# A change to a kernel

A Trainium2 kernel in raw Bass. Each change is traced through the code before it is run; then its result is given, and at the end why.

## The inputs

From the reference program:

~~~python
kernel_name = 'mk_vit_tower_d1_tok_img256_r4_731083'
~~~

The reference program's inputs, by name, type and shape:

~~~text
x: float32 [64, 1, 224, 224]
L0_tok_weight: float32 [1600, 64]
L0_tok_bias: float32 [64]
L0_attn_w_qkv: float32 [192, 64]
L0_attn_b_qkv: float32 [192]
L0_attn_w_proj: float32 [64, 64]
L0_attn_b_proj: float32 [64]
L0_attn_scale: float32 []
L0_attn_riem_scale: float32 []
L0_attn_grassman_scale: float32 []
L0_attn_bn_gamma: float32 [24]
L0_attn_bn_beta: float32 [24]
L0_attn_bn_mean: float32 [24]
L0_attn_bn_var: float32 [24]
L0_attn_conv_w: float32 [8, 24]
L0_attn_conv_b: float32 [8]
L0_ffn_router_w1: float32 [64, 32]
L0_ffn_router_b1: float32 [32]
L0_ffn_router_w2: float32 [32, 6]
L0_ffn_router_b2: float32 [6]
L0_ffn_expert_w1: float32 [6, 64, 64]
L0_ffn_expert_b1: float32 [6, 64]
L0_ffn_expert_w2: float32 [6, 64, 64]
L0_ffn_expert_b2: float32 [6, 64]
L0_ffn_expert_w3: float32 [6, 64, 64]
L0_ffn_expert_b3: float32 [6, 64]
~~~

## The kernel

This version passes the check below. Parts that the changes do not touch are left out, as marked.

~~~python
from contextlib import ExitStack
import concourse.bass as bass
from concourse import mybir
B, IMG = 64, 224
PH, PW, SH, SW = 64, 25, 64, 12
NH = (IMG - PH) // SH + 1
NW = (IMG - PW) // SW + 1
N = NH * NW
C, H = 64, 8
D = C // H
E, RH = 6, 32
EPS = 1e-5
PAIRS = B // 2
COLS = PAIRS * N
GROUPS = 4
GP = PAIRS // GROUPS
GN = GP * N
NC4 = 4
NI = 8
QB = (N + NI - 1) // NI
HI = H * NI
QM = (QB + 1) * NI
XW = SW * (NW - 1) + PW
SP = GP // 2
SN = SP * N
STEPS = 2 * GROUPS
STRIPS = SP * NH
PER = NW + 2
RAWS, ROWS = 3, 2
XG = STRIPS * PER * SW
HS = STRIPS // 2
EN = HS * NW
BG = 2 * XG
DVE_PHASES = (8, 8, 8, 8, 8, 8, 8, 8)
GRAM_BANKS = [7, 6] * 8
SELECT_BANK, COLUMN_BANK, KEY_BANKS = (0, 6), (1, 7), ((0, 1), (6, 7))
WO = (PW + 1) // 2
TOK = WO * C
TT = 2 * N
VW = H * 4 * D
BESIDE = 10
LATE, LATE_AT = 9, 11
T2 = PAIRS // 2
BP = PAIRS // 2
BT = T2 // 2
EW = 2 * E
ROUTE_LOGITS = 3
ROUTE_TOP = ROUTE_LOGITS + 3 + 3 * (E - 1) + 2
ROUTE_ALL = ROUTE_TOP + 5
# ... lines 50 to 59 left out
COL, NCOLS = _columns()
VEC = {n: i for i, n in enumerate(
# ... lines 62 to 64 left out
def vit_tower_kernel(nc, x, wpack, out):
    f32 = mybir.dt.float32
    f32r = mybir.dt.float32r
    ALU = mybir.AluOpType
    ACT = mybir.ActivationFunctionType
    AX = mybir.AxisListType.X
    ds = bass.ds
    with ExitStack() as ctx:
        def sb(name, shape, dtype=f32):
            return ctx.enter_context(nc.sbuf_tensor(name, shape, dtype))
        PS = ctx.enter_context(nc.psum_tensor("banks", [128, 8 * 512], f32))
        bank = [PS[:, 512 * i:512 * (i + 1)] for i in range(8)]
        def bank_pair(i, rows, n):
            return PS[0:rows, 512 * i:512 * (i + 2)].rearrange("p (r c) -> p r c", r=2)[:, :, 0:n]
        W = sb("weights", [128, NCOLS - TOK])
        taps = sb("taps", [128, 2 * TOK])
        def w(name, rows=128):
            a, b = COL[name]
            return W[0:rows, a - TOK:b - TOK]
        def tap(u, r):
            a = (0 if u % 2 == r else TOK) + (u // 2) * C
            return taps[64 * r:64 * r + 64, a:a + C]
        def vec(name, rows=128, n=1):
            a = COL["vec"][0] - TOK + VEC[name]
            return W[0:rows, a:a + n]
# ... lines 90 to 94 left out
        KBD = sb("kbd", [128, PAIRS * 2 * N])
        VBD = sb("vbd", [128, PAIRS * VW])
# ... lines 97 to 118 left out
        wdram = [nc.dram_tensor(f"weight_rows_{g}_dram", (EW, GN), f32, kind="Internal").ap() for g in range(GROUPS)]
# ... lines 120 to 123 left out
        def raw(e):
            return pixels_sb[0][:, (e % RAWS) * XG:(e % RAWS + 1) * XG]
        def phases(g):
            return pixels_sb[1][:, (g % ROWS) * BG:(g % ROWS + 1) * BG].rearrange("p (u s k c) -> p u s k c", u=SW, s=2, k=2)
        at = [0]
        def part(b, n):
            a = at[0]
            at[0] += n
            assert at[0] <= (RAWS * XG, ROWS * BG)[b], at[0]
            return pixels_sb[b][:, a:a + n]
# ... lines 134 to 159 left out
        NR = 2 * E * BT
# ... lines 161 to 163 left out
        S = {n: ctx.enter_context(nc.semaphore(n)) for n in """
# ... lines 165 to 172 left out
            rh_mm rh_done lg_mm lg_done lt_mm route route_exp wt_mm wt_done
            swapped l1 h1_done l2 h2a_done h2b_act h2b_dve wrows_out wsp_in0 wsp_in1 scaled third outt_done out_tr tiles_out stored
            """.split()}
        block = ctx.enter_context(nc.Block())
        outf = out[:, :, :].rearrange("b n c -> (b n) c")
        def gcols(g):
            return slice(g * GN, (g + 1) * GN)
        SHARED = 8
        def output_bank(g):
            return bank[(5, 5, 6, 7)[g]]
        def slot(buf, g):
            return buf[:, (g % 2) * GN:(g % 2 + 1) * GN]
# ... lines 185 to 192 left out
        def norm_parts(buf, g, tag=""):
            a = (GROUPS * (tag == "2") + g) * 8
            return buf[:, a:a + 8]
# ... lines 196 to 244 left out
        def _(pool):
# ... lines 246 to 262 left out
            def inverse_std(g, tag=""):
                pool.wait_ge(S[f"eps{tag}_s"], g + 1)
                pool.tensor_tensor(norm_parts(rstd, g, tag), norm_parts(var_eps, g, tag), minus_half[0:TT, 0:8],
                                   ALU.pow).then_inc(S[f"pow{tag}_s"], 1)
                pool.wait_ge(S[f"pow{tag}_s"], g + 1)
# ... lines 268 to 276 left out
            def keys(b):
                for g in (2 * b, 2 * b + 1):
                    pool.wait_ge(S["k_done"], g + 1)
                    pool.tensor_copy(kbd[:, g * GP:(g + 1) * GP, 0, :],
                                     k_sb[:, gcols(g)].rearrange("p (a n) -> p a n", n=N)).then_inc(S["kbd_k"], 1)
# ... lines 282 to 291 left out
            def second_products():
                pool.wait_ge(S["sel_cp"], 1)
                pool.wait_ge(S["z_mm"], 1)
                J = D // 2
# ... lines 296 to 357 left out
        def steady(step, lo, hi):
            for s in range(lo, hi):
                step(s, s % 2, True)
        @block.scalar
        def _(act):
            def squares_ln(g):
                act.wait_ge(S["cen_mm"], g + 1)
                if g >= 2:
                    act.wait_ge(S["var_mm"], g - 1)
                nc.scalar.activation(slot(sq, g), bank[2][:, 0:GN], ACT.Square).then_inc(S["sq_done"], 1)
            def squares_ln2(g):
                act.wait_ge(S["xc2_done"], g + 1)
                if g >= 2:
                    act.wait_ge(S["var2_mm"], g - 1)
                nc.scalar.activation(slot(sq, g), slot(xc, g), ACT.Square).then_inc(S["sq2_done"], 1)
            def center(g):
                if g >= 2:
                    act.wait_ge(S["xn_done"], g - 1)
                nc.scalar.activation(slot(xc, g), bank[2][:, 0:GN], ACT.Copy).then_inc(S["xc_done"], 1)
            def load_table(i, function):
                nc.scalar.activation(spare[:, i:i + 1], minus_half[:, 0:1], function, scale=-1.0).then_inc(S["table"], 1)
            def pivot_roots(b):
                act.wait_ge(S["pivots"], b + 1)
                nc.scalar.activation(small[:, 32:64], small[:, 0:32], ACT.Sqrt).then_inc(S["qr_pow"], 1)
            def act_copy(dst, src):
                return nc.scalar.activation(dst, src, ACT.Copy)
            def sort(e):
                to_phases(act, act_copy, e, DVE_PHASES[e], SW, "sort_a")
# ... lines 386 to 395 left out
            def queries(g):
                act.wait_ge(S["q_mm"], g + 1)
                nc.scalar.activation(q_sb[:, gcols(g)], bank[4][:, 0:GN], ACT.Identity,
                                     bias=vec("bq")).then_inc(S["q_done"], 1)
            def keys(g):
                act.wait_ge(S["k_mm"], g + 1)
                nc.scalar.activation(k_sb[:, gcols(g)], bank[5][:, 0:GN], ACT.Identity,
                                     bias=vec("bk")).then_inc(S["k_done"], 1)
# ... lines 404 to 411 left out
            def qk_tokens(t):
                act.wait_ge(S["tok_tr"], t + 1)
                if t >= 2:
                    act.wait_ge(S["gram_mm"], t - 1)
                nc.scalar.activation(qk_tok[t % 2], bank[4 + t % 2][0:N, :], ACT.Copy).then_inc(S["qk_tok_done"], 1)
            def grass_keys(b):
                for g in (2 * b, 2 * b + 1):
                    act.wait_ge(S["kp_mm"], g + 1)
                    nc.scalar.activation(kbd[:, g * GP:(g + 1) * GP, 1, :],
                                         bank[KEY_BANKS[b][g % 2]][:, 0:GN].rearrange("p (a n) -> p a n", n=N),
                                         ACT.Copy).then_inc(S["kp_done"], 1)
# ... lines 423 to 464 left out
            keys(3)
            qk_tokens(12)
            qk_tokens(13)
            grass_keys(0)
            qk_tokens(14)
            qk_tokens(15)
            def squares(s, u, wait):
                if wait:
                    act.wait_ge(S["mix"], s - 1)
                act.wait_ge(S["dots"], s + 1)
                src = bank_pair(0, 128, 8 * N)
                e = er[u][:, 0:8 * N].rearrange("p (g c n) -> p g c n", g=2, n=N)
                r = er[u][:, 8 * N:24 * N].rearrange("p (g c) -> p g c", g=2)
                nc.scalar.activation(e, src.rearrange("p g (c k n) -> p g c k n", k=2, n=N)[:, :, :, 0, :],
                                     ACT.Copy).then_inc(S["sq3"], 1)
                nc.scalar.activation(r, src, ACT.Square).then_inc(S["sq3"], 1)
            def exponentials(s, u, wait):
                act.wait_ge(S["sub_s"], s + 1)
                if wait:
                    act.wait_ge(S["tr_s"], s - 1)
                dst = pr[u][:, :].rearrange("p (c g n) -> p (c g) n", g=2, n=64)[:, :, 0:N]
                nc.scalar.activation(dst, tb[u].rearrange("p (a n) -> p a n", n=N),
                                     ACT.Exp).then_inc(S["exp_s"], 1)
            def keys_out(s, u, wait):
                act.wait_ge(S["tr_s"], s + 1)
                if wait:
                    act.wait_ge(S["av_s"], s - 1)
                nc.scalar.activation(pts[u][0:64 + N, :].rearrange("p (h x i) -> p x h i", h=H, i=NI)[:, 0:QB],
                                     bank[4][0:64 + N, 0:QB * HI].rearrange("p (x h i) -> p x h i", x=QB, h=H),
                                     ACT.Copy).then_inc(S["pt_s"], 1)
            def values_out(s):
                act.wait_ge(S["av_s"], s + 1)
                nc.scalar.activation(stash[:, s * 2 * N:(s + 1) * 2 * N].rearrange("p (k n) -> p k n", k=2),
                                     bank[5][:, 0:128].rearrange("p (k n) -> p k n", k=2)[:, :, 0:N], ACT.Copy).then_inc(S["stash_s"], 1)
            def step(s, u, steady=False):
                if steady or 3 <= s < PAIRS + 3:
                    keys_out(s - 3, 1 - u, steady or s >= 5)
                if steady or 2 <= s < PAIRS + 2:
                    exponentials(s - 2, u, steady or s >= 4)
                if steady or s < PAIRS:
                    squares(s, u, steady or s >= 2)
                if 3 <= s < LATE + 3:
                    values_out(s - 3)
            def swap_halves():
                act.wait_ge(S["w_late"], 16)
                b2 = W[:, COL["vec"][0] - TOK + VEC["b2_0"]:COL["vec"][0] - TOK + VEC["b2_0"] + 3]
                for half in range(2):
                    r, other = slice(64 * half, 64 * half + 64), slice(64 * (1 - half), 64 * (1 - half) + 64)
                    nc.scalar.activation(w3s[r, :], w("w3")[other, :], ACT.Copy).then_inc(S["swapped"], 1)
                    nc.scalar.activation(b2s[r, :], b2[other, :], ACT.Copy).then_inc(S["swapped"], 1)
                act.wait_ge(S["swapped"], 4)
            def projection_weights():
                act.wait_ge(S["wproj_mm"], 1)
                nc.scalar.activation(wproj[:, :], bank[6][:, 0:128], ACT.Copy).then_inc(S["wproj_done"], 1)
                nc.scalar.activation(bproj[:, :], bank[6][:, 128:129], ACT.Identity, bias=vec("bproj")).then_inc(S["wproj_done"], 1)
            def router_hidden(b):
                for g in (2 * b, 2 * b + 1):
                    act.wait_ge(S["rh_mm"], g + 1)
                    nc.scalar.activation(slot(rh, g)[0:2 * RH], bank[6 + g % 2][0:2 * RH, 0:GN], ACT.Relu,
                                         bias=vec("br1", 2 * RH)).then_inc(S["rh_done"], 1)
            def router_logits(b):
                for g in (2 * b, 2 * b + 1):
                    act.wait_ge(S["lg_mm"], g + 1)
                    if g >= 2:
                        act.wait_ge(S["lt_mm"], 1)
                    nc.scalar.activation(slot(lg, g)[0:2 * E], bank[6 + g % 2][0:2 * E, 0:GN], ACT.Identity,
                                         bias=vec("br2", 2 * E)).then_inc(S["lg_done"], 1)
            def router_exp(b, k):
                act.wait_ge(S["route"], b * ROUTE_ALL + (ROUTE_LOGITS, ROUTE_TOP)[k])
                nc.scalar.activation(rt[(1, 5)[k]][0:TT, :], rt[(0, 4)[k]][0:TT, :], ACT.Exp).then_inc(S["route_exp"], 1)
            def weights_out(b):
                for g in (2 * b, 2 * b + 1):
                    act.wait_ge(S["wt_mm"], g + 1)
                    if g >= 2:
                        act.wait_ge(S["third"], 3 * (g - 1))
                        act.wait_ge(S["wrows_out"], 32)
                    nc.scalar.activation(slot(wt, g), bank[6 + g % 2][0:EW, 0:GN], ACT.Copy).then_inc(S["wt_done"], 1)
            def hidden_first(m):
                act.wait_ge(S["l1"], m + 1)
                if m >= 2:
                    act.wait_ge(S["l2"], m - 1)
                nc.scalar.activation(h1[m % 2].rearrange("p (i n) -> p i n", i=2), bank_pair(0, 128, GN), ACT.Relu,
                                     bias=vec(f"b1_{m % 3}")).then_inc(S["h1_done"], 1)
            def hidden_second(m):
                g, j = divmod(m, 3)
                act.wait_ge(S["l2"], m + 1)
                if g >= 2:
                    act.wait_ge(S["third"], 3 * (g - 1))
                lo, hi = slice(0, 64), slice(64, 128)
                a, b = h2[2 * (g % 2)], h2[2 * (g % 2) + 1]
                cols = slice(j * GN, (j + 1) * GN)
                nc.scalar.activation(a[lo, cols], bank[2][lo, 0:GN], ACT.Relu, bias=vec(f"b2_{j}")[lo]).then_inc(S["h2a_done"], 1)
                nc.scalar.activation(a[hi, cols], bank[3][hi, 0:GN], ACT.Relu, bias=vec(f"b2_{j}")[hi]).then_inc(S["h2a_done"], 1)
                if m < SHARED:
                    nc.scalar.activation(b[hi, cols], bank[2][hi, 0:GN], ACT.Relu, bias=b2s[hi, j:j + 1]).then_inc(S["h2b_act"], 1)
            def tiles_out(g):
                act.wait_ge(S["out_tr"], g + 1)
                nc.scalar.activation(osb[0:TT, g * 8 * C:(g + 1) * 8 * C], output_bank(g)[0:TT, 0:8 * C],
                                     ACT.Copy).then_inc(S["tiles_out"], 1)
            for s in range(6):
                step(s, s % 2)
                if s == 4:
                    pivot_roots(1)
            steady(step, 6, 8)
            value_tokens(2)
            steady(step, 8, 9)
            value_tokens(3)
            steady(step, 9, 11)
            act.wait_ge(S["sel_mm"], 2)
            nc.scalar.activation(iqk, bank[6][:, 0:256], ACT.Copy).then_inc(S["sel_cp"], 1)
            steady(step, 11, 13)
            act.wait_ge(S["z_mm"], 2)
            nc.scalar.activation(zcols, bank[7][:, 0:D * BP], ACT.Copy).then_inc(S["z_cp"], 1)
            steady(step, 13, 15)
            grass_keys(1)
            steady(step, 15, 18)
            swap_halves()
            projection_weights()
            steady(step, 18, 20)
            for s in range(20, PAIRS + 3):
                step(s, s % 2)
                if s == 21:
                    squares_ln2(0)
                    squares_ln2(1)
                elif s == 26:
                    router_hidden(0)
                elif s == 27:
                    router_logits(0)
                elif s == 28:
                    router_exp(0, 0)
                elif s == 30:
                    router_exp(0, 1)
                elif s == 32:
                    weights_out(0)
            hidden_first(0)
            hidden_second(0)
            hidden_first(1)
            hidden_second(1)
            squares_ln2(2)
            squares_ln2(3)
            hidden_first(2)
            hidden_second(2)
            hidden_first(3)
            hidden_second(3)
            router_hidden(1)
            router_logits(1)
            hidden_first(4)
            hidden_second(4)
            router_exp(1, 0)
            hidden_first(5)
            tiles_out(0)
            hidden_second(5)
            hidden_first(6)
            router_exp(1, 1)
            hidden_second(6)
            hidden_first(7)
            hidden_second(7)
            hidden_first(8)
            weights_out(1)
            tiles_out(1)
            for m in range(8, 12):
                hidden_second(m)
                if m < 11:
                    hidden_first(m + 1)
            tiles_out(2)
            tiles_out(3)
        @block.vector
        def _(dve):
            count = {}
            def link(ins, name):
                count[name] = count.get(name, 0) + 1
                ins.then_inc(S[name], 1)
                dve.wait_ge(S[name], count[name])
            def sort(e):
                to_phases(dve, nc.vector.tensor_copy, e, 0, DVE_PHASES[e], "sort_v")
            def center2(g):
                dve.wait_ge(S["cen2_mm"], g + 1)
                if g >= 2:
                    dve.wait_ge(S["xn2_done"], g - 1)
                nc.vector.tensor_copy(slot(xc, g), bank[6 + g % 2][:, 0:GN]).then_inc(S["xc2_done"], 1)
            def variance_eps(g, var_bank, tag=""):
                dve.wait_ge(S[f"var{tag}_mm"], g + 1)
                nc.vector.tensor_scalar(norm_parts(var_eps, g, tag), bank[var_bank][0:TT, 500:508], EPS, None,
                                        ALU.add).then_inc(S[f"eps{tag}_s"], 1)
            def scale_ln(g):
                dve.wait_ge(S["bc_mm"], g + 1)
                dve.wait_ge(S["xc_done"], g + 1)
                nc.vector.tensor_tensor(n_sb[:, gcols(g)], slot(xc, g), bank[3][:, 0:GN], ALU.mult).then_inc(S["xn_done"], 1)
            def scale_ln2(g):
                dve.wait_ge(S["bc2_mm"], g + 1)
                dve.wait_ge(S["xc2_done"], g + 1)
                nc.vector.tensor_tensor(q_sb[:, gcols(g)], slot(xc, g), bank[6 + g % 2][:, 0:GN], ALU.mult)\
                    .then_inc(S["xn2_done"], 1)
            def keys(g):
                dve.wait_ge(S["k_mm"], g + 1)
                nc.vector.tensor_scalar(k_sb[:, gcols(g)], bank[5][:, 0:GN], vec("bk"), None, ALU.add).then_inc(S["k_done"], 1)
            def gram_blocks(t):
                dve.wait_ge(S["gram_mm"], t + 1)
                if t >= 2:
                    dve.wait_ge(S["cgram_done"], t - 1)
                if t == BT:
                    dve.wait_ge(S["g_mm"], 1)
                gm = gmask[t % 2].rearrange("p (a h d) -> p a h d", a=4, h=H)
                nc.vector.tensor_tensor(gm, bank[GRAM_BANKS[t]][:, 0:4 * C].rearrange("p (a h d) -> p a h d", a=4, d=D),
                                        w("headmask").unsqueeze(1).unsqueeze(3).to_broadcast([128, 4, H, D]),
                                        ALU.mult).then_inc(S["gmask_done"], 1)
                dve.wait_ge(S["gmask_done"], t + 1)
                nc.vector.tensor_reduce(cgram.rearrange("p (d a) -> p a d", d=D)[:, 4 * (t % BT):4 * (t % BT) + 4, :],
                                        gm.rearrange("p a h d -> p a d h"), AX, ALU.add).then_inc(S["cgram_done"], 1)
            A = aug.rearrange("p (h d c) -> p h d c", h=4, d=D)
            rc = small[:, 64:68]
            lrow = small[:, 68:96].rearrange("p (h i) -> p h i", h=4)
            u_ = small[:, 96:128].rearrange("p (h d) -> p h d", h=4)
            npv = small[:, 128:132]
            nrc = small[:, 132:136]
            lc = small[:, 136:164].rearrange("p (h i) -> p h i", h=4)
            sg = small[:, 164:196]
            def qr_load(b):
                if b == 0:
                    dve.wait_ge(S["w_rest"], 16)
                    dve.wait_ge(S["sort_v"], STEPS)
                    dve.wait_ge(S["sort_a"], STEPS)
                nc.vector.tensor_copy(A[:, :, :, 2 * D:3 * D],
                                      w("eye8").rearrange("p (d c) -> p d c", d=D).unsqueeze(1)
                                      .to_broadcast([128, 4, D, D])).then_inc(S["aug_done"], 1)
                dve.wait_ge(S["atop_mm"], b + 1)
                nc.vector.tensor_copy(A[:, :, :, D:2 * D],
                                      bank[2 + 4 * b][:, 0:256].rearrange("p (n h d) -> p h d n", n=D, h=4)).then_inc(S["aug_done"], 1)
                dve.wait_ge(S["g_mm"], b + 1)
                nc.vector.tensor_copy(A[:, :, :, 0:D],
                                      bank[3 + 4 * b][:, 0:256].rearrange("p (n h d) -> p h d n", n=D, h=4)).then_inc(S["aug_done"], 1)
                dve.wait_ge(S["aug_done"], 3 * (b + 1))
            def eliminate(j):
                m = D - 1 - j
                link(nc.vector.reciprocal(rc, A[:, :, j, j]), "elim")
                link(nc.vector.tensor_tensor(lrow[:, :, 0:m], A[:, :, j, j + 1:D],
                                             rc.unsqueeze(2).to_broadcast([128, 4, m]), ALU.mult), "elim")
                tmp = etmp[:, 0:4 * m * 16].rearrange("p (h i c) -> p h i c", h=4, i=m)
# ... lines 703 to 706 left out
            def qr_pivots(b):
                diag = aug.rearrange("p (h r) -> p h r", h=4)[:, :, 0:D * 3 * D:3 * D + 1]
                piv = small[:, 0:32].rearrange("p (h d) -> p h d", h=4)
                nc.vector.tensor_copy(piv, diag).then_inc(S["pivots"], 1)
            def qr_scale(b):
                dve.wait_ge(S["qr_pow"], b + 1)
                link(nc.vector.reciprocal(small[:, 32:64], small[:, 32:64]), "elim")
                rs = small[:, 32:64].rearrange("p (h d) -> p h d", h=4)
                both = A[:, :, :, D:3 * D]
                link(nc.vector.tensor_tensor(both, both, rs.unsqueeze(3).to_broadcast([128, 4, D, 2 * D]), ALU.mult), "elim")
# ... lines 717 to 731 left out
            def signed_inverse(b):
                link(nc.vector.tensor_scalar(sg, small[:, 96:128], 1.0, None, ALU.add), "lu")
                if b == 1:
                    dve.wait_ge(S["sel_mm"], 1)
                nc.vector.tensor_tensor(linv.rearrange("p (h j c) -> p h j c", h=4, j=D), A[:, :, :, 2 * D:3 * D],
                                        sg.rearrange("p (h d) -> p h d", h=4).unsqueeze(3).to_broadcast([128, 4, D, D]),
                                        ALU.mult).then_inc(S["linv_done"], 1)
            def q_times_k(b):
                dve.wait_ge(S["sel_mm"], b + 1)
                J = D // 2
# ... lines 742 to 839 left out
            def normalise(s, u):
                dve.wait_ge(S["av_s"], s + 1)
                nc.vector.reciprocal(rsum[u], bank[5][:, 64:64 + N]).then_inc(S["rsum_s"], 1)
                dve.wait_ge(S["rsum_s"], s - LATE + 1)
                nc.vector.tensor_tensor(n_sb[:, ds(s * N, N)], bank[5][:, 0:N], rsum[u], ALU.mult).then_inc(S["on_s"], 1)
            def normalise_late(s):
                dve.wait_ge(S["stash_s"], s + 1)
                num, den = stash[:, s * 2 * N:(s * 2 + 1) * N], stash[:, (s * 2 + 1) * N:(s + 1) * 2 * N]
                nc.vector.reciprocal(den, den).then_inc(S["late_sum"], 1)
                dve.wait_ge(S["late_sum"], s + 1)
                nc.vector.tensor_tensor(n_sb[:, s * N:(s + 1) * N], num, den, ALU.mult).then_inc(S["late_s"], 1)
            def step(s, u, steady=False, between=None):
                if between is not None:
                    between()
                if steady or 1 <= s < PAIRS + 1:
                    row_max(s - 1, 1 - u, steady or s >= 3)
                if LATE + 3 <= s < PAIRS + 3:
                    normalise(s - 3, 1 - u)
                if LATE_AT <= s < LATE_AT + LATE:
                    normalise_late(s - LATE_AT)
            def hidden_second(m):
                g, j = divmod(m, 3)
                dve.wait_ge(S["l2"], m + 1)
                if g >= 2:
                    dve.wait_ge(S["third"], 3 * (g - 1))
                dve.wait_ge(S["swapped"], 4)
                for r, at in ((slice(0, 64), 3), (slice(64, 128), 2))[0:1 if m < SHARED else 2]:
                    nc.vector.tensor_scalar(h2[2 * (g % 2) + 1][r, j * GN:(j + 1) * GN], bank[at][r, 0:GN],
                                            b2s[r, j:j + 1], 0.0, ALU.add, ALU.max).then_inc(S["h2b_dve"], 1)
            def residual(b):
                for g in (2 * b, 2 * b + 1):
                    dve.wait_ge(S["proj_mm"], g + 1)
                    nc.vector.scalar_tensor_tensor(k_sb[:, gcols(g)], bank[6 + g % 2][:, 0:GN], bproj[:, :],
                                                   h_sb[:, gcols(g)], ALU.add, ALU.add).then_inc(S["h_attn"], 1)
            def v3(a):
                return a[0:TT, :].rearrange("p (t e) -> p t e", e=E)
            def bc(a):
                return a[0:TT, :].unsqueeze(2).to_broadcast([TT, 2 * BT, E])
            def link_r(ins):
                link(ins, "route")
            pv, rank, ge = v3(rt[2]), v3(rt[3]), v3(rt[6])
            def route_logits(b):
                lt = bank[6][0:TT, 0:NR].rearrange("p (t e) -> p t e", e=E)
                dve.wait_ge(S["lt_mm"], b + 1)
                if b == 1:
                    dve.wait_ge(S["wt_mm"], 2)
                link_r(nc.vector.reduce_max(r1[0][0:TT, :], lt, AX))
                link_r(nc.vector.tensor_tensor(v3(rt[0]), lt, bc(r1[0]), ALU.subtract))
                link_r(nc.vector.memset(rt[3][0:TT, :], 0.0))
                assert count["route"] == b * ROUTE_ALL + ROUTE_LOGITS
            def route_rank(b, part):
                if part == 1:
                    return route_top(b)
                dve.wait_ge(S["route_exp"], 2 * b + 1)
                link_r(nc.vector.reduce_sum(r1[1][0:TT, :], v3(rt[1]), AX))
                link_r(nc.vector.reciprocal(r1[1][0:TT, :], r1[1][0:TT, :]))
                link_r(nc.vector.tensor_tensor(v3(rt[2]), v3(rt[1]), bc(r1[1]), ALU.mult))
                rank_shifts(1, 3)
            def rank_shifts(lo, hi):
                for s in range(lo, hi):
                    link_r(nc.vector.tensor_tensor(ge[:, :, s:E], pv[:, :, 0:E - s], pv[:, :, s:E], ALU.is_ge))
                    link_r(nc.vector.tensor_tensor(rank[:, :, s:E], rank[:, :, s:E], ge[:, :, s:E], ALU.add))
                    link_r(nc.vector.scalar_tensor_tensor(rank[:, :, 0:E - s], rank[:, :, 0:E - s], 1.0,
                                                          ge[:, :, s:E], ALU.add, ALU.subtract))
            def route_top(b):
                rank_shifts(3, E)
                link_r(nc.vector.reduce_max(r1[2][0:TT, :], pv, AX))
                link_r(nc.vector.tensor_tensor(v3(rt[4]), pv, bc(r1[2]), ALU.subtract))
                assert count["route"] == b * ROUTE_ALL + ROUTE_TOP
            def route_weights(b):
                link_r(nc.vector.tensor_scalar(rt[3][0:TT, :], rt[3][0:TT, :], 2.0, None, ALU.is_lt))
                dve.wait_ge(S["route_exp"], 2 * b + 2)
                link_r(nc.vector.tensor_tensor(rt[6][0:TT, :], rt[5][0:TT, :], rt[3][0:TT, :], ALU.mult))
                link_r(nc.vector.reduce_sum(r1[3][0:TT, :], v3(rt[6]), AX))
                link_r(nc.vector.reciprocal(r1[0][0:TT, :], r1[3][0:TT, :]))
                link_r(nc.vector.tensor_tensor(v3(rt[0]), v3(rt[6]), bc(r1[0]), ALU.mult))
                assert count["route"] == (b + 1) * ROUTE_ALL
            def scale(m, half):
                g, j = divmod(m, 3)
                dve.wait_ge(S[f"wsp_in{g % 2}"], 64 * (g // 2 + 1))
                if half == 0:
                    dve.wait_ge(S["h2a_done"], 2 * m + 2)
                else:
                    dve.wait_ge(S["h2b_act"], min(m + 1, SHARED))
                    dve.wait_ge(S["h2b_dve"], m + 1 + max(0, m + 1 - SHARED))
                a = h2[2 * (g % 2) + half][:, j * GN:(j + 1) * GN]
                nc.vector.tensor_tensor(a, a, wsp[g % 2][:, (3 * half + j) * GN:(3 * half + j + 1) * GN], ALU.mult)\
                    .then_inc(S["scaled"], 1)
            def add_residual(g):
                dve.wait_ge(S["third"], 3 * (g + 1))
                if g >= 2:
                    dve.wait_ge(S["out_tr"], g - 1)
                nc.vector.tensor_tensor(outt[g % 2], output_bank(g)[:, 0:GN], k_sb[:, gcols(g)], ALU.add).then_inc(S["outt_done"], 1)
            def factorise(i):
                if i < D - 1:
                    eliminate(i)
                elif i == D - 1:
                    qr_pivots(1)
                elif i == D:
                    qr_scale(1)
                elif i <= 2 * D:
                    signs(i - D - 1)
                else:
                    signed_inverse(1)
            at_step = {0: ((), (0,)), 1: ((), (1,)), 2: ((2,), (3,)), 3: ((4,), (5,)), 4: ((6, 7), ()), 5: ((), (8, 9)),
                       6: ((10,), (11,)), 7: ((12,), (13,)), 8: ((14,), (15,)), 9: ((16,), (17,))}
            for s in range(0, 14):
                mid, after = at_step.get(s, ((), ()))
                step(s, s % 2, s >= 6, lambda: [factorise(i) for i in mid])
                if s == 0:
                    qr_load(1)
                for i in after:
                    factorise(i)
            steady(step, 14, 20)
            mid = {29: lambda: route_rank(0, 0), 30: lambda: route_rank(0, 1), 32: lambda: route_weights(0)}
            for s in range(20, PAIRS + 3):
                step(s, s % 2, False, mid.get(s))
                if s == 20:
                    residual(0)
                elif s == 21:
                    center2(0)
                    center2(1)
                elif s == 22:
                    variance_eps(0, 6, "2")
                    variance_eps(1, 7, "2")
                elif s == 24:
                    scale_ln2(0)
                    scale_ln2(1)
                elif s == 28:
                    route_logits(0)
            hidden_second(0)
            residual(1)
            scale(0, 0)
            hidden_second(1)
            center2(2)
            center2(3)
            scale(0, 1)
            variance_eps(2, 6, "2")
            variance_eps(3, 7, "2")
            scale(1, 0)
            hidden_second(2)
            scale(1, 1)
            scale_ln2(2)
            scale_ln2(3)
            hidden_second(3)
            scale(2, 0)
            scale(2, 1)
            scale(3, 0)
            hidden_second(4)
            route_logits(1)
            scale(3, 1)
            add_residual(0)
            route_rank(1, 0)
            hidden_second(5)
            scale(4, 0)
            scale(4, 1)
            route_rank(1, 1)
            hidden_second(6)
            scale(5, 0)
            scale(5, 1)
            route_weights(1)
            hidden_second(7)
            add_residual(1)
            for m in range(8, 12):
                hidden_second(m)
                scale(m - 2, 0)
                scale(m - 2, 1)
            scale(10, 0)
            scale(10, 1)
            add_residual(2)
            scale(11, 0)
            scale(11, 1)
            add_residual(3)
        @block.tensor
        def _(pe):
            def embed(g, u0, u1):
                if u0 == 0:
                    pe.wait_ge(S["sort_v"], 2 * g + 2)
                    if g >= 1:
                        pe.wait_ge(S["gelu_done"], 4 * g)
                    else:
                        pe.wait_ge(S["taps_done"], 2)
                for u in range(u0, u1):
                    if u == DVE_PHASES[2 * g]:
                        pe.wait_ge(S["sort_a"], 2 * g + 2)
                    j = u // SW
                    for r in range(2):
                        rr = slice(64 * r, 64 * r + 64)
                        for s in range(2):
                            src = phases(g)[rr, u % SW, s].rearrange("p k (a j) -> p (k a) j", j=PER)[:, :, j:j + NW]
                            last = nc.tensor.matmul(bank[r][64 * s:64 * s + 64, 0:2 * EN], tap(u, r), src,
                                                    start=(u == 0), stop=(u == PW - 1))
                if u1 == PW:
                    last.then_inc(S["embed"], 1)
            def center(g, center_bank, src, tag=""):
                nc.tensor.matmul(bank[center_bank][:, 0:GN], w("center"), src[:, gcols(g)],
                                 start=True, stop=True).then_inc(S[f"cen{tag}_mm"], 1)
            def variance(g, var_bank, tag=""):
                for t in range(4):
                    last = nc.tensor.matmul(bank[var_bank][0:TT, 500 + 2 * t:502 + 2 * t], slot(sq, g)[:, t * TT:(t + 1) * TT],
                                            w("avg")[:, 0:128:64], start=True, stop=True)
                last.then_inc(S[f"var{tag}_mm"], 1)
            def broadcast(g, bc_bank, tag=""):
                pe.wait_ge(S[f"pow{tag}_s"], g + 1)
                for t in range(4):
                    for half in range(2):
                        r = norm_parts(rstd, g, tag)[:, 2 * t + half:2 * t + half + 1].to_broadcast([TT, C])
                        last = nc.tensor.matmul(bank[bc_bank][64 * half:64 * half + 64, t * TT:(t + 1) * TT], r,
                                                ident[0:TT, 0:TT], start=True, stop=True)
                last.then_inc(S[f"bc{tag}_mm"], 1)
            def center1(g):
                pe.wait_ge(S["gelu_done"], 4 * (g + 1))
                if g >= 1:
                    pe.wait_ge(S["xc_done"], g)
                    pe.wait_ge(S["sq_done"], g)
                if g == 2:
                    pe.wait_ge(S["aug_done"], 2)
                center(g, 2, h_sb)
            def variance1(g):
                pe.wait_ge(S["sq_done"], g + 1)
                if g >= 1:
                    pe.wait_ge(S["xn_done"], g)
                if g == 2:
                    pe.wait_ge(S["aug_done"], 3)
                variance(g, 3)
            def broadcast1(g):
                broadcast(g, 3)
            def q_and_k(g):
                pe.wait_ge(S["xn_done"], g + 1)
                if g >= 1:
                    pe.wait_ge(S["qk_tok_done"], 4 * g)
                nc.tensor.matmul(bank[4][:, 0:GN], w("wq"), n_sb[:, gcols(g)], start=True, stop=True).then_inc(S["q_mm"], 1)
                nc.tensor.matmul(bank[5][:, 0:GN], w("wk"), n_sb[:, gcols(g)], start=True, stop=True).then_inc(S["k_mm"], 1)
            def tokens(t):
                pe.wait_ge(S["q_done"], t // 4 + 1)
                pe.wait_ge(S["k_done"], t // 4 + 1)
                if t >= 2:
                    pe.wait_ge(S["qk_tok_done"], t - 1)
                for a in range(2):
                    c = slice((2 * t + a) * N, (2 * t + a + 1) * N)
                    for k, src in enumerate((q_sb, k_sb)):
                        last = nc.tensor.transpose(bank[4 + t % 2][0:N, (2 * a + k) * 128:(2 * a + k + 1) * 128], src[:, c], ident)
                last.then_inc(S["tok_tr"], 1)
            def values_of(g):
# ... lines 1084 to 1111 left out
            def to_rows(dst, src):
                for n in range(D):
                    for r0 in range(0, 128, 32):
                        last = nc.tensor.matmul(dst[r0:r0 + 32, n * 32:(n + 1) * 32], src[:, n * 32:(n + 1) * 32],
                                                ident[:, r0:r0 + 32], start=True, stop=True)
                return last
# ... lines 1118 to 1125 left out
            def gram_rows(b):
                pe.wait_ge(S["cgram_done"], (b + 1) * BT)
                pe.wait_ge(S["xn_done"], 2 * (b + 1))
                to_rows(bank[3 + 4 * b], cgram).then_inc(S["g_mm"], 1)
# ... lines 1130 to 1141 left out
            def m_to_columns(b):
                pe.wait_ge(S["mstep"], (D // 2 + 2) * (b + 1))
                for c in range(D):
                    for i in range(4):
                        last = nc.tensor.matmul(bank[COLUMN_BANK[b]][32 * i:32 * i + 32, c * BP:(c + 1) * BP], mmat[:, c * 32:(c + 1) * 32],
                                                w("eye64")[:, BP * i:BP * (i + 1)], start=True, stop=True)
                last.then_inc(S["z_mm"], 1)
# ... lines 1149 to 1164 left out
            def at(f, *args):
                return lambda: f(*args)
            def cvec():
                pe.wait_ge(S["prep"], 11)
                for k in range(3):
                    last = nc.tensor.matmul(bank[7][0:HI, 508:509], w("conv", HI)[:, k * HI:(k + 1) * HI], mixc[0:HI, k:k + 1],
                                            start=(k == 0), stop=(k == 2))
                last.then_inc(S["cvec_mm"], 1)
# ... lines 1173 to 1244 left out
            def block_at(c, r):
                x = 4 * r + 2 * (c % 2) + (c // 2 if r == 0 else 1 - c // 2)
                return min(x, QB - 1)
# ... lines 1248 to 1298 left out
            def projection_weights():
                pe.wait_ge(S["perm_done"], 1)
                nc.tensor.matmul(bank[6][:, 0:128], perm[:, :], w("wproj"), start=True, stop=True)
                nc.tensor.matmul(bank[6][:, 128:129], w("wproj"), vec("bv"), start=True, stop=True).then_inc(S["wproj_mm"], 1)
# ... lines 1303 to 1320 left out
            def center2(b):
                pe.wait_ge(S["h_attn"], 2 * b + 2)
                for g in (2 * b, 2 * b + 1):
                    center(g, 6 + g % 2, k_sb, "2")
            def variance2(b):
                for g in (2 * b, 2 * b + 1):
                    pe.wait_ge(S["xc2_done"], g + 1)
                    pe.wait_ge(S["sq2_done"], g + 1)
                    variance(g, 6 + g % 2, "2")
            def broadcast2(b):
                for g in (2 * b, 2 * b + 1):
                    broadcast(g, 6 + g % 2, "2")
            def router_hidden(b):
                for g in (2 * b, 2 * b + 1):
                    pe.wait_ge(S["xn2_done"], g + 1)
                    nc.tensor.matmul(bank[6 + g % 2][0:2 * RH, 0:GN], w("wr1"), q_sb[:, gcols(g)],
                                     start=True, stop=True).then_inc(S["rh_mm"], 1)
            def router_logits(b):
                for g in (2 * b, 2 * b + 1):
                    pe.wait_ge(S["rh_done"], g + 1)
                    nc.tensor.matmul(bank[6 + g % 2][0:2 * E, 0:GN], w("wr2", 2 * RH), slot(rh, g)[0:2 * RH],
                                     start=True, stop=True).then_inc(S["lg_mm"], 1)
            def router_transposes(b):
                pe.wait_ge(S["lg_done"], 2 * b + 2)
                for t in range(BT):
                    last = nc.tensor.transpose(bank[6][0:TT, t * 2 * E:(t + 1) * 2 * E], lg[0:2 * E, t * TT:(t + 1) * TT],
                                               ident[0:2 * E, 0:2 * E])
                last.then_inc(S["lt_mm"], 1)
            def route_weights(b):
                pe.wait_ge(S["route"], (b + 1) * ROUTE_ALL)
                for g in (2 * b, 2 * b + 1):
                    for t in range(4):
                        tt = 4 * (g % 2) + t
                        last = nc.tensor.transpose(bank[6 + g % 2][0:EW, t * TT:(t + 1) * TT],
                                                   rt[0][0:TT, tt * EW:(tt + 1) * EW], ident[0:TT, 0:TT])
                    last.then_inc(S["wt_mm"], 1)
            def layer1(m):
                g, j = divmod(m, 3)
                pe.wait_ge(S["xn2_done"], g + 1)
                pe.wait_ge(S["h1_done"], m)
                for c in range(2):
                    for r in range(2):
                        rows = slice(64 * r, 64 * r + 64)
                        last = nc.tensor.matmul(bank[r][64 * c:64 * c + 64, 0:GN],
                                                w("w1")[rows, j * 128 + 64 * c:j * 128 + 64 * c + 64],
                                                q_sb[rows, gcols(g)], start=True, stop=True)
                last.then_inc(S["l1"], 1)
            def layer2(m):
                j = m % 3
                pe.wait_ge(S["h1_done"], m + 1)
                pe.wait_ge(S["h2a_done"], 2 * m)
                pe.wait_ge(S["h2b_act"], min(m, SHARED))
                pe.wait_ge(S["h2b_dve"], m + max(0, m - SHARED))
                for i in range(2):
                    for k in range(2):
                        rows = slice(64 * k, 64 * k + 64)
                        to = i if k == 0 else 1 - i
                        last = nc.tensor.matmul(bank[2 + k][64 * to:64 * to + 64, 0:GN],
                                                w("w2")[rows, j * 128 + 64 * k:j * 128 + 64 * k + 64],
                                                h1[m % 2][rows, i * GN:(i + 1) * GN], start=True, stop=True)
                last.then_inc(S["l2"], 1)
            def third_layer(m):
                g, j = divmod(m, 3)
                if j == 0:
                    if g == 0:
                        pe.wait_ge(S["on_s"], PAIRS - LATE)
                    elif g == 1:
                        pe.wait_ge(S["tiles_out"], 1)
                    pe.wait_ge(S["wt_done"], g + 1)
                    nc.tensor.matmul(output_bank(g)[:, 0:GN], w("b3", EW), slot(wt, g), start=True, stop=False)
                pe.wait_ge(S["scaled"], 2 * m + 2)
                pe.wait_ge(S["swapped"], 4)
                for half in range(2):
                    wk = w("w3") if half == 0 else w3s
                    last = nc.tensor.matmul(output_bank(g)[64 * half:64 * half + 64, 0:GN], wk[:, j * C:(j + 1) * C],
                                            h2[(2 * g + half) % 4][:, j * GN:(j + 1) * GN], start=False, stop=(j == 2))
                last.then_inc(S["third"], 1)
            def output_tiles(g):
                pe.wait_ge(S["outt_done"], g + 1)
                for t in range(4):
                    last = nc.tensor.transpose(output_bank(g)[0:TT, t * 2 * C:(t + 1) * 2 * C], outt[g % 2][:, t * TT:(t + 1) * TT], ident)
                last.then_inc(S["out_tr"], 1)
            step(0, 0)
            for s in range(1, 6):
                step(s, s % 2)
            steady(step, 6, 8)
            values_of(2)
            steady(step, 8, 9)
            values_of(3)
            steady(step, 9, 11)
            select_q_and_k(1)
            step(11, 1, True)
            step(12, 0, True)
            m_to_columns(1)
            step(13, 1, True)
            step(14, 0, True)
            grass_keys(1)
            step(15, 1, True)
            pe.wait_ge(S["kp_done"], 4)
            steady(step, 16, 18)
            projection_weights()
            steady(step, 18, 20)
            after = {20: project, 21: center2, 22: variance2, 24: broadcast2, 26: router_hidden, 27: router_logits, 28: router_transposes,
                     32: route_weights}
            for s in range(20, PAIRS + 3):
                step(s, s % 2)
                if s in after:
                    after[s](0)
                elif s == PAIRS + 1:
                    layer1(0)
                elif s == PAIRS + 2:
                    layer2(0)
            layer1(1)
            project(1)
            layer2(1)
            center2(1)
            layer1(2)
            variance2(1)
            layer2(2)
            layer1(3)
            broadcast2(1)
            third_layer(0)
            third_layer(1)
            layer2(3)
            router_hidden(1)
            layer1(4)
            router_logits(1)
            third_layer(2)
            layer2(4)
            router_transposes(1)
            layer1(5)
            output_tiles(0)
            layer2(5)
            layer1(6)
            third_layer(3)
            third_layer(4)
            layer2(6)
            layer1(7)
            third_layer(5)
            layer2(7)
            layer1(8)
            route_weights(1)
            output_tiles(1)
            for m in range(8, 12):
                layer2(m)
                if m < 11:
                    layer1(m + 1)
                if m >= 9:
                    third_layer(m - 3)
            third_layer(9)
            output_tiles(2)
            third_layer(10)
            third_layer(11)
            output_tiles(3)
def _pack(np, f):
    P = np.zeros((128, NCOLS), np.float32)
    def at(name):
        a, b = COL[name]
        return P[:, a:b]
    tok = f["L0_tok_weight"].reshape(PH, PW, C)
    ta = at("tok").reshape(128, WO, C)
    for w in range(PW):
        v, par = divmod(w, 2)
        ta[64 * par:64 * par + 64, v] = tok[:, w]
    at("tok")[:] = ta.reshape(128, -1)
    V = at("vec")
    def rep(a, times):
        return np.concatenate([a] * times)
    bqkv = f["L0_attn_b_qkv"]
    V[:, VEC["tok_bias"]] = rep(f["L0_tok_bias"], 2)
    for i, n in enumerate(("bq", "bk", "bv")):
        V[:, VEC[n]] = rep(bqkv[i * C:(i + 1) * C], 2)
    V[:, VEC["bproj"]] = rep(f["L0_attn_b_proj"], 2)
    V[0:2 * RH, VEC["br1"]] = rep(f["L0_ffn_router_b1"], 2)
    V[0:2 * E, VEC["br2"]] = rep(f["L0_ffn_router_b2"], 2)
    for j in range(3):
        V[:, VEC[f"b1_{j}"]] = f["L0_ffn_expert_b1"][2 * j:2 * j + 2].reshape(-1)
        V[:, VEC[f"b2_{j}"]] = f["L0_ffn_expert_b2"][2 * j:2 * j + 2].reshape(-1)
    for k in range(3):
        for src, n in (("gamma", "gamma"), ("beta", "beta"), ("mean", "mean"), ("var", "var")):
            V[0:HI, VEC[f"{n}_{k}"]] = np.repeat(f[f"L0_attn_bn_{src}"][k * H:(k + 1) * H], NI)
        V[:, VEC[f"scale_{k}"]] = f[("L0_attn_scale", "L0_attn_riem_scale", "L0_attn_grassman_scale")[k]]
    V[0:HI, VEC["conv_b"]] = np.repeat(f["L0_attn_conv_b"], NI)
    V[:, VEC["eps"]] = EPS
    at("ident")[:] = np.eye(128)
    at("eye64")[0:64] = np.eye(64)
    at("eye64")[64:128] = np.eye(64)
    for half in range(2):
        s = slice(64 * half, 64 * half + 64)
        at("center")[s, s] = np.eye(64) - 1.0 / 64
        at("avg")[s, s] = 1.0 / 64
        for h in range(H):
            at("headmask")[64 * half + D * h:64 * half + D * h + D, h] = 1.0
        at("wq")[s, s] = f["L0_attn_w_qkv"][0:C].T
        at("wk")[s, s] = f["L0_attn_w_qkv"][C:2 * C].T
        at(("wv_a", "wv_b")[half])[s, :] = f["L0_attn_w_qkv"][2 * C:].T
        at("wproj")[s, s] = f["L0_attn_w_proj"].T
        at("wr1")[s, RH * half:RH * half + RH] = f["L0_ffn_router_w1"]
        at("wr2")[RH * half:RH * half + RH, E * half:E * half + E] = f["L0_ffn_router_w2"]
        for part in range(2):
            r = EW * part + E * half
            at("b3")[r:r + E, s] = f["L0_ffn_expert_b3"]
            at("erow")[r:r + E, E * half:E * half + E] = np.eye(E)
        for e in range(E):
            c0 = (e // 2) * 128 + 64 * (e % 2)
            at("w1")[s, c0:c0 + 64] = f["L0_ffn_expert_w1"][e]
    for e in range(E):
        r = 64 * (e % 2)
        c0 = (e // 2) * 128 + r
        at("w2")[r:r + 64, c0:c0 + 64] = f["L0_ffn_expert_w2"][e]
        at("w3")[r:r + 64, (e // 2) * C:(e // 2 + 1) * C] = f["L0_ffn_expert_w3"][e]
    at("eye8")[:] = np.eye(D).reshape(-1)
    for k in range(3):
        for i in range(NI):
            rows = at("conv")[i:HI:NI]
            rows[:, k * HI + i:(k + 1) * HI:NI] = f["L0_attn_conv_w"][:, k * H:(k + 1) * H].T
    return P
def kernel(**inputs):
    import numpy as _np
    import concourse.bacc as _bacc
    from concourse.bass_utils import run_bass_kernel_spmd as _run
    f = {k: _np.asarray(v) for k, v in inputs.items()}
    arrays = {"in_x_dram": _np.ascontiguousarray(f["x"]), "in_w_dram": _pack(_np, f)}
    nc = _bacc.Bacc("TRN2", target_bir_lowering=False, num_devices=1)
    f32 = mybir.dt.float32
    x = nc.dram_tensor("in_x_dram", (B, 1, IMG, IMG), f32, kind="ExternalInput").ap()
    wp = nc.dram_tensor("in_w_dram", (128, NCOLS), f32, kind="ExternalInput").ap()
    out = nc.dram_tensor("out_0_dram", (B, N, C), f32, kind="ExternalOutput").ap()
# ... lines 1549 to 1552 left out
~~~

## The check

Each version is built for the chip and then run in the instruction-level simulator with its race detector on. The run must end, and the outputs must be finite and agree with the reference within bounds. A version can fail by a data race, a semaphore race, a deadlock, NaN or inf, wrong values, a read of memory that it has not written, or a refusal by the build. The simulator fills memory that was never written with NaN and refuses most reads of bytes that still belong to an earlier tile.

## Change 1, to the kernel above

~~~diff
--- before.py
+++ after.py
@@ -605,27 +605,30 @@
             hidden_first(2)
             hidden_second(2)
             hidden_first(3)
+            router_hidden(1)
             hidden_second(3)
-            router_hidden(1)
             router_logits(1)
             hidden_first(4)
+            router_exp(1, 0)
             hidden_second(4)
-            router_exp(1, 0)
             hidden_first(5)
             tiles_out(0)
             hidden_second(5)
+            router_exp(1, 1)
             hidden_first(6)
-            router_exp(1, 1)
             hidden_second(6)
             hidden_first(7)
             hidden_second(7)
+            weights_out(1)
             hidden_first(8)
-            weights_out(1)
+            hidden_second(8)
+            hidden_first(9)
             tiles_out(1)
-            for m in range(8, 12):
-                hidden_second(m)
-                if m < 11:
-                    hidden_first(m + 1)
+            hidden_second(9)
+            hidden_first(10)
+            hidden_second(10)
+            hidden_first(11)
+            hidden_second(11)
             tiles_out(2)
             tiles_out(3)
         @block.vector
@@ -969,44 +972,52 @@
                     route_logits(0)
             hidden_second(0)
             residual(1)
-            scale(0, 0)
             hidden_second(1)
             center2(2)
             center2(3)
+            scale(0, 0)
             scale(0, 1)
             variance_eps(2, 6, "2")
             variance_eps(3, 7, "2")
+            hidden_second(2)
             scale(1, 0)
-            hidden_second(2)
             scale(1, 1)
             scale_ln2(2)
             scale_ln2(3)
-            hidden_second(3)
             scale(2, 0)
             scale(2, 1)
-            scale(3, 0)
+            hidden_second(3)
+            route_logits(1)
+            add_residual(0)
             hidden_second(4)
-            route_logits(1)
-            scale(3, 1)
-            add_residual(0)
             route_rank(1, 0)
             hidden_second(5)
+            route_rank(1, 1)
+            hidden_second(6)
+            scale(3, 0)
+            scale(3, 1)
+            route_weights(1)
+            hidden_second(7)
             scale(4, 0)
             scale(4, 1)
-            route_rank(1, 1)
-            hidden_second(6)
             scale(5, 0)
             scale(5, 1)
-            route_weights(1)
-            hidden_second(7)
+            hidden_second(8)
             add_residual(1)
-            for m in range(8, 12):
-                hidden_second(m)
-                scale(m - 2, 0)
-                scale(m - 2, 1)
+            hidden_second(9)
+            scale(6, 0)
+            scale(6, 1)
+            hidden_second(10)
+            scale(7, 0)
+            scale(7, 1)
+            scale(8, 0)
+            scale(8, 1)
+            hidden_second(11)
+            scale(9, 0)
+            scale(9, 1)
+            add_residual(2)
             scale(10, 0)
             scale(10, 1)
-            add_residual(2)
             scale(11, 0)
             scale(11, 1)
             add_residual(3)
@@ -1435,38 +1446,42 @@
             layer2(1)
             center2(1)
             layer1(2)
+            layer2(2)
             variance2(1)
-            layer2(2)
             layer1(3)
             broadcast2(1)
             third_layer(0)
+            router_hidden(1)
+            layer2(3)
             third_layer(1)
-            layer2(3)
-            router_hidden(1)
+            router_logits(1)
             layer1(4)
-            router_logits(1)
             third_layer(2)
+            router_transposes(1)
             layer2(4)
-            router_transposes(1)
             layer1(5)
             output_tiles(0)
             layer2(5)
             layer1(6)
-            third_layer(3)
-            third_layer(4)
             layer2(6)
             layer1(7)
+            layer2(7)
+            third_layer(3)
+            route_weights(1)
+            layer1(8)
+            third_layer(4)
+            layer2(8)
+            layer1(9)
             third_layer(5)
-            layer2(7)
-            layer1(8)
-            route_weights(1)
             output_tiles(1)
-            for m in range(8, 12):
-                layer2(m)
-                if m < 11:
-                    layer1(m + 1)
-                if m >= 9:
-                    third_layer(m - 3)
+            layer2(9)
+            layer1(10)
+            layer2(10)
+            third_layer(6)
+            layer1(11)
+            third_layer(7)
+            layer2(11)
+            third_layer(8)
             third_layer(9)
             output_tiles(2)
             third_layer(10)
~~~

### Trace

1. The hunks, in order.
   - ACT tail: `router_hidden(1)`, `router_exp(1, 0)`, `router_exp(1, 1)` and `weights_out(1)` each move one call earlier, past `hidden_second(3)`, `hidden_second(4)`, `hidden_first(6)` and `hidden_first(8)`. `tiles_out(1)` now follows `hidden_first(9)`, and the loop 8..11 is unrolled. Touched: `rh`, `lg`, `rt`, `wt`, `h1`, `h2`, banks 0-3 and 5-7; `rh_done`, `route_exp`, `wt_done`, `h1_done`, `h2a_done`.
   - DVE tail: the `scale` calls move later and `hidden_second` calls earlier. `route_logits(1)` and `add_residual(0)` come before `hidden_second(4)`. Touched: `h2`, `outt`, `rt`; `scaled`, `h2b_dve`, `route`, `outt_done`.
   - PE tail: `layer2(2)` goes before `variance2(1)`. `router_hidden(1)`, `router_logits(1)` and `router_transposes(1)` move earlier. `third_layer(3..8)` moves later, and `route_weights(1)` now follows `third_layer(3)`. Touched: banks 0-3, 5-7; `l1`, `l2`, `third`, `wt_mm`.

2. Start of the tail. PE `layer2(2)` waits `h1_done` >= 3, so it needs ACT `hidden_first(2)`, which is queued behind `squares_ln2(2)` and `squares_ln2(3)`. Those wait `xc2_done` 3 and 4 from DVE `center2`, queued behind DVE `hidden_second(1)` (`l2` >= 2). PE has issued `layer2(1)` and `center2(1)` before `layer2(2)`, and `cen2_mm` needs `h_attn` 4 from `residual(1)`. Does `squares_ln2(3)` need the variance now placed after `layer2(2)`? Its guard is `act.wait_ge(S["var2_mm"], g - 1)`, value 2, given by the first two variances. No cycle.

3. The second normalisation. PE `broadcast2(1)` waits `pow2_s` 3 and 4, which follow `eps2_s`, which follows DVE `variance_eps(2/3)`. In the DVE order these come after `scale(0, 0)` and `scale(0, 1)`, needing `wsp_in0` 64, `h2a_done` 2 and `h2b_dve` 1. All are earlier work, and `variance2(1)` precedes the broadcast. Bank 6 or 7 is rewritten by `router_hidden(1)` only after `pe.wait_ge(S["xn2_done"], g + 1)`, so the DVE read of the broadcast is complete.

4. Router on ACT. `router_hidden(1)` waits `rh_mm` 3 and 4. PE issues those after `third_layer(0)`, which needs `scaled` 2; DVE has reached that. `scale_ln2(2)` sits after DVE `hidden_second(2)` (`l2` 3, given by `layer2(2)`). PE `layer2(3)` needs `h1_done` 4, and `hidden_first(3)` is queued before `router_hidden(1)`. ACT `hidden_second(3)` then has `l2` 4, and `router_logits(1)` has `lg_mm` 3 and 4. Each edge points to something already queued ahead of its waiter.

5. Middle trips, m = 3..5. PE `third_layer(2)` needs `scaled` 6; DVE does `scale(2, 0)` and `scale(2, 1)` before `hidden_second(3)`, so `third` reaches 3. `router_transposes(1)` needs `lg_done` 4. DVE `route_logits(1)` needs `lt_mm` 2 and `wt_mm` 2, then `add_residual(0)` needs `third` 3. PE `layer2(4)` needs `h2a_done` 8 and `h2b_dve` 4, both from m = 3. `output_tiles(0)` gets `outt_done` 1; ACT `tiles_out(0)` gets `out_tr` 1. These close.

6. Does `router_exp(1, 1)` ahead of `hidden_first(6)` block? It waits `route` = ROUTE_ALL + ROUTE_TOP, reached at the end of DVE `route_rank(1, 1)`. That sits behind DVE `hidden_second(5)` (`l2` >= 6). PE `layer2(5)` is ahead of `layer2(6)` and needs `h1_done` 6, that is `hidden_first(5)`, already issued. DVE does not need `hidden_first(6)` here.

7. m = 6 and 7. Both `hidden_second(6)` calls wait `third` >= 3, which holds, so the `h2` buffers 0 and 1 are free. PE `layer2(7)` needs `h1_done` 8, `h2a_done` 14 and `h2b_dve` 7; ACT `hidden_first(7)` and both `hidden_second(6)` supply them. PE `third_layer(3)` waits `tiles_out` 1, `wt_done` 2 and `scaled` 8; DVE `scale(3, 1)` gives 8. `third` becomes 4.

8. PE `route_weights(1)` waits `route` >= 2 * ROUTE_ALL. DVE `route_weights(1)` follows `scale(3, 1)` and needs `route_exp` 4, already given. So `wt_mm` reaches 3 and 4. PE `layer1(8)` needs `h1_done` 8 and gives `l1` 9. `third_layer(4)` needs `scaled` 10, available after DVE `hidden_second(7)` and `scale(4, 1)`; `third` becomes 5.

9. The moved `weights_out(1)` on ACT stands after `hidden_second(7)` and before `hidden_first(8)`. Its loop runs g = 2 and g = 3, with
   `act.wait_ge(S["third"], 3 * (g - 1))`.
   For g = 2 the value is 3, met. For g = 3 it is 6. The question is whether `third` can reach 6 without anything behind this wait.
   `third` gains one per `third_layer`: m = 0..4 give 5, and the sixth increment is `third_layer(5)`.

10. PE order after `third_layer(4)`: `layer2(8)`, `layer1(9)`, `third_layer(5)`. `layer2(8)` starts with `pe.wait_ge(S["h1_done"], m + 1)`, value 9. Each `hidden_first(m)` increments `h1_done` once, so 9 comes only from `hidden_first(8)`. On ACT that call is queued behind the g = 3 wait of `weights_out(1)`. Waits on a queue are met in program order, so ACT waits for `third` 6, PE holds `third_layer(5)` behind `h1_done` 9, and neither value has another source in the tail. The step-9 question ends in a closed cycle: ACT to PE to ACT.
    In the version before the change, `hidden_first(8)` preceded `weights_out(1)` and `third_layer(5)` preceded `layer2(7)`, so both edges pointed backwards.

11. The DVE cannot break it. It finishes `scale(5, 1)` (`scaled` 12), then stops at `hidden_second(8)` on `l2` >= 9, which PE never issues. The increments of `third` and `h1_done` are all in printed code; `third_layer` and `hidden_first` are fully shown.

12. Remaining places, briefly. `third_layer(6)` writes bank 6 after `wt_done` 3, which covers the ACT read of bank 6. `tiles_out(1)` after `hidden_first(9)` waits `out_tr` 2, from `output_tiles(1)`; it comes after the stall. Could a race be met first? Up to the stall, the guards include `h1_done` for banks 0/1, `h2a_done`, `h2b_act` and `h2b_dve` for banks 2/3, `outt_done` and `tiles_out` for bank 5, and `xn2_done`, `rh_done`, `lg_done` and `route` for banks 6/7. Any aliasing of the buffers in left-out lines cannot be judged.

13. Weighing. The cycle between `weights_out(1)` at g = 3 and `layer2(8)` is certain on every schedule, since it rests on counts and program order alone. No earlier fault was found. The forecast is a hang, with ACT at `third` >= 6 and PE at `h1_done` >= 9.

Verdict before the run: it deadlocks (chance of passing: 2 in 100).

### Result

The version deadlocked.

~~~text
DeadlockException: Deadlock detected!
simulate(): machine quiescent with 5 timeline(s) still parked — deadlock:
  Core 0: ACT waits for PE, PE waits for ACT.
  Core 0: ACT is stuck at I-934 (EventSemaphore, just before kernel.py:541): third (Sem213) is 5 and must be >= 6. PE I-5352 (Matmult, kernel.py:1406) would add 1, but comes 13 instructions after I-5337, where PE is stuck; 6 more instructions would add to it.
  Core 0: PE is stuck at I-5337 (EventSemaphore, just before kernel.py:1389): h1_done (Sem204) is 8 and must be >= 9. ACT I-938 (Activation, kernel.py:546) would add 1, but comes 3 instructions after I-934, where ACT is stuck; 3 more instructions would add to it.
  Core 0: SP is stuck at I-141 (DMACopy, kernel.py:217): wt_done (Sem201) is 3 and must be >= 4. ACT I-935 (Activation, kernel.py:541) would add 1, but comes 1 instruction after I-934, where ACT is stuck.
  Core 0: DVE is stuck at I-2049 (EventSemaphore, just before kernel.py:870): l2 (Sem205) is 8 and must be >= 9. PE I-5342 (Matmult, kernel.py:1389) would add 1, but comes 5 instructions after I-5337, where PE is stuck; 3 more instructions would add to it.
  Core 0: PL is stuck at I-5446 (EventSemaphore, just after kernel.py:265): barrier_Pool_Activation_PE_DVE_SP_gather (Sem96) is 0 and must be >= 4. ACT I-5437 (Drain, just after kernel.py:562) would add 1, but comes 26 instructions after I-934, where ACT is stuck; 3 more instructions would add to it.
~~~

## Trying a fix

Step 10 found it: ACT at `third` 5 of 6 and PE at `h1_done` 8 of 9 form its cycle. A repair must put `third_layer(5)` ahead of `layer2(8)`; its `scaled` 12 needs only `l2` 8. Moving that PE call keeps `weights_out(1)` early.

~~~diff
--- before.py
+++ after.py
@@ -1471,7 +1471,7 @@
             layer1(8)
             third_layer(4)
+            third_layer(5)
             layer2(8)
             layer1(9)
-            third_layer(5)
             output_tiles(1)
             layer2(9)
~~~

DVE reaches `scale(5, 1)` before its `l2` 9 wait, so PE can raise `third` to 6; ACT then passes g = 3 and issues `hidden_first(8)`, giving `h1_done` 9. The remaining printed counts close: `outt_done` 2 after `l2` 9, `scaled` 14 before `third_layer(6)`, `scaled` 20 after `l2` 12. The risk left lies in the DMA waits of the left-out SP lines and in a race that the stall hid. Chance of passing: 90 in 100.

The patched version passed the check.

The pass confirms that the cycle is gone and that no fault behind the stall shows; the patched version was not run on a chip. The patch cures the fault and gives up the later place of `third_layer(5)`, behind `layer2(8)` and `layer1(9)`. Moving ACT `weights_out(1)` behind `hidden_first(8)` would also open the cycle, so "must" in the try is too strict. "needs only `l2` 8" is too narrow: `scale(5, 1)` also waits on `wsp_in1`, `h2b_act` and `h2b_dve`.

## Why change 1 failed

The rule comes from the code: each queue meets its waits in program order, so two waits, each ahead of the other's supplier, can never be met. The Trainium skill's page "Debugging Trainium Hangs" lists unsatisfiable semaphore waits as a hang cause, so a chip would hang too (not run).

The trace in hindsight. The forecast was right, and steps 9 and 10 decided it. Step 1's summary is too broad: `third_layer(7)` and `third_layer(8)` keep their places, and DVE `scale(2, 0)` and `scale(2, 1)` move earlier, ahead of `hidden_second(3)`; the forecast does not rest on this. Step 11's claim about the sources is borne out: `third_layer(5)` to `third_layer(11)` are seven increments, the message's one plus "6 more", and `hidden_first(8)` to `hidden_first(11)` are four, its one plus "3 more". Its prediction that DVE stops on `l2` at 8 also matches. The first run shows that the waits examined in steps 2 to 8 were met. Step 12 left aliasing in omitted lines open; the patched version ran the accesses after the stall as well and passed.

To carry over. When calls are reordered in an engine's queue, recompute each wait's count at its new place and follow the instruction that supplies it back through its own queue.
